# Prologue of the attention kernel reordered: first K/V projection, LayerNorm tiles, weight splitting and first scores redistributed over the engines

A Trainium2 kernel in raw Bass, reviewed for correctness before it was run.

## The reference

~~~python
import numpy as np
import jax
import jax.numpy as jnp
def _softmax(x, axis=-1):
    return jax.nn.softmax(x, axis=axis)
def _gelu(x):
    return jax.nn.gelu(x, approximate=True)
def _silu(x):
    return jax.nn.silu(x)
def _sigmoid(x):
    return jax.nn.sigmoid(x)
def _layernorm(x, axis=-1, eps=1e-05):
    m = jnp.mean(x, axis=axis, keepdims=True)
    v = jnp.var(x, axis=axis, keepdims=True)
    return (x - m) / jnp.sqrt(v + eps)
def _scatter_add(tgt, idx, src, axis=0):
    return tgt.at[idx].add(src)
def _segment_sum(src, seg, n):
    return jax.ops.segment_sum(src, seg, n)
kernel_name = 'mk_recurrent_d1_jaxref_r8_622ddb'
def setup_inputs(seed: int=0):
    np.random.seed(seed)
    _w = jnp.asarray
    def _L0_attn_setup():
        import jax, jax.numpy as jnp
        import numpy as np
        import math
        B, S, DM = (1, 256, 512)
        H, HKV, HD = (32, 8, 128)
        EPS = 1e-06
        NEG_INF = -1e+30
        def _alibi_slopes(n_heads: int) -> np.ndarray:
            start = 2 ** (-2 ** (-(math.log2(n_heads) - 3)))
            return np.array([start * start ** i for i in range(n_heads)], dtype=np.float32)
        def _rmsnorm(t, w):
            tf = t.astype(jnp.float32)
            inv = jax.lax.rsqrt(jnp.mean(tf * tf, axis=-1, keepdims=True) + EPS)
            return (tf * inv * w).astype(t.dtype)
        key = jax.random.key(seed)
        ks = jax.random.split(key, 5)
        std = 0.02
        return {'x': jax.random.normal(ks[0], (B, S, DM), dtype=jnp.float32), 'Wq': jax.random.normal(ks[1], (H * HD, DM), dtype=jnp.float32) * std, 'Wk': jax.random.normal(ks[2], (HKV * HD, DM), dtype=jnp.float32) * std, 'Wv': jax.random.normal(ks[3], (HKV * HD, DM), dtype=jnp.float32) * std, 'Wo': jax.random.normal(ks[4], (H * HD, DM), dtype=jnp.float32).T * (std / math.sqrt(2 * 32)), 'q_norm_w': jnp.ones((HD,), dtype=jnp.float32), 'k_norm_w': jnp.ones((HD,), dtype=jnp.float32)}
    _L0_attn_in = _L0_attn_setup()
    def _L0_ffn_setup():
        import jax, jax.numpy as jnp
        import numpy as np
        GROUP_SIZE = 128
        def dequantize(imatrix, scales, zeros, group_size, out_dtype):
            rs = jnp.repeat(scales, group_size, axis=0)
            rz = jnp.repeat(zeros, group_size, axis=0)
            return ((imatrix.astype(rs.dtype) - rz.astype(rs.dtype)) * rs).astype(out_dtype)
        key = jax.random.key(seed)
        ks = jax.random.split(key, 10)
        H, I, G = (512, 1792, GROUP_SIZE)
        B, S = (4, 256)
        x = jax.random.normal(ks[0], (B, S, H), dtype=jnp.float32)
        gate_w = jax.random.randint(ks[1], (H, I), 0, 16, dtype=jnp.int32)
        gate_z = jax.random.randint(ks[2], (H // G, I), 0, 16, dtype=jnp.int32)
        gate_s = jax.random.uniform(ks[3], (H // G, I), dtype=jnp.float32) * 0.01
        up_w = jax.random.randint(ks[4], (H, I), 0, 16, dtype=jnp.int32)
        up_z = jax.random.randint(ks[5], (H // G, I), 0, 16, dtype=jnp.int32)
        up_s = jax.random.uniform(ks[6], (H // G, I), dtype=jnp.float32) * 0.01
        down_w = jax.random.randint(ks[7], (I, H), 0, 16, dtype=jnp.int32)
        down_z = jax.random.randint(ks[8], (I // G, H), 0, 16, dtype=jnp.int32)
        down_s = jax.random.uniform(ks[9], (I // G, H), dtype=jnp.float32) * 0.01
        return {'x': x, 'gate_w': gate_w, 'gate_z': gate_z, 'gate_s': gate_s, 'up_w': up_w, 'up_z': up_z, 'up_s': up_s, 'down_w': down_w, 'down_z': down_z, 'down_s': down_s}
    _L0_ffn_in = _L0_ffn_setup()
    _d = {'L0_attn_x': _L0_attn_in['x'], 'L0_attn_Wq': _L0_attn_in['Wq'], 'L0_attn_Wk': _L0_attn_in['Wk'], 'L0_attn_Wv': _L0_attn_in['Wv'], 'L0_attn_Wo': _L0_attn_in['Wo'], 'L0_attn_q_norm_w': _L0_attn_in['q_norm_w'], 'L0_attn_k_norm_w': _L0_attn_in['k_norm_w'], 'L0_ffn_gate_w': _L0_ffn_in['gate_w'], 'L0_ffn_gate_z': _L0_ffn_in['gate_z'], 'L0_ffn_gate_s': _L0_ffn_in['gate_s'], 'L0_ffn_up_w': _L0_ffn_in['up_w'], 'L0_ffn_up_z': _L0_ffn_in['up_z'], 'L0_ffn_up_s': _L0_ffn_in['up_s'], 'L0_ffn_down_w': _L0_ffn_in['down_w'], 'L0_ffn_down_z': _L0_ffn_in['down_z'], 'L0_ffn_down_s': _L0_ffn_in['down_s']}
    _x0 = _d['L0_attn_x']
    _d['L0_attn_x'] = jax.random.normal(jax.random.fold_in(jax.random.key(seed), 1), (1, 1024, 512), dtype=_x0.dtype)
    del _x0
    return _d
def reference(L0_attn_x, L0_attn_Wq, L0_attn_Wk, L0_attn_Wv, L0_attn_Wo, L0_attn_q_norm_w, L0_attn_k_norm_w, L0_ffn_gate_w, L0_ffn_gate_z, L0_ffn_gate_s, L0_ffn_up_w, L0_ffn_up_z, L0_ffn_up_s, L0_ffn_down_w, L0_ffn_down_z, L0_ffn_down_s):
    def _L0_attn_ref(x, Wq, Wk, Wv, Wo, q_norm_w, k_norm_w):
        import jax, jax.numpy as jnp
        import numpy as np
        import math
        B, S, DM = (1, 256, 512)
        H, HKV, HD = (32, 8, 128)
        EPS = 1e-06
        NEG_INF = -1e+30
        def _alibi_slopes(n_heads: int) -> np.ndarray:
            start = 2 ** (-2 ** (-(math.log2(n_heads) - 3)))
            return np.array([start * start ** i for i in range(n_heads)], dtype=np.float32)
        def _rmsnorm(t, w):
            tf = t.astype(jnp.float32)
            inv = jax.lax.rsqrt(jnp.mean(tf * tf, axis=-1, keepdims=True) + EPS)
            return (tf * inv * w).astype(t.dtype)
        b, s, _ = x.shape
        G = H // HKV
        q = (x @ Wq.T).reshape(b, s, H, HD).transpose(0, 2, 1, 3)
        k = (x @ Wk.T).reshape(b, s, HKV, HD).transpose(0, 2, 1, 3)
        v = (x @ Wv.T).reshape(b, s, HKV, HD).transpose(0, 2, 1, 3)
        q = _rmsnorm(q, q_norm_w)
        k = _rmsnorm(k, k_norm_w)
        qg = q.reshape(b, HKV, G, s, HD)
        scores = jnp.einsum('bkgqd,bksd->bkgqs', qg, k) / math.sqrt(HD)
        slopes = jnp.asarray(_alibi_slopes(H)).reshape(HKV, G)
        pos = jnp.arange(s, dtype=jnp.float32)
        rel = pos[None, :] - pos[:, None]
        bias = jnp.where(rel > 0, NEG_INF, slopes[:, :, None, None] * rel)
        attn = jax.nn.softmax(scores + bias[None], axis=-1)
        out = jnp.einsum('bkgqs,bksd->bkgqd', attn, v)
        out = out.reshape(b, H, s, HD).transpose(0, 2, 1, 3).reshape(b, s, H * HD)
        return out @ Wo.T
    def _L0_ffn_ref(x, gate_w, gate_z, gate_s, up_w, up_z, up_s, down_w, down_z, down_s):
        import jax, jax.numpy as jnp
        import numpy as np
        GROUP_SIZE = 128
        def dequantize(imatrix, scales, zeros, group_size, out_dtype):
            rs = jnp.repeat(scales, group_size, axis=0)
            rz = jnp.repeat(zeros, group_size, axis=0)
            return ((imatrix.astype(rs.dtype) - rz.astype(rs.dtype)) * rs).astype(out_dtype)
        dt = x.dtype
        gate_proj = dequantize(gate_w, gate_s, gate_z, GROUP_SIZE, dt)
        up_proj = dequantize(up_w, up_s, up_z, GROUP_SIZE, dt)
        down_proj = dequantize(down_w, down_s, down_z, GROUP_SIZE, dt)
        gate = jax.nn.silu(jnp.dot(x, gate_proj))
        up = jnp.dot(x, up_proj)
        return jnp.dot(gate * up, down_proj)
    x = L0_attn_x
    xn = _layernorm(x, axis=-1)
    s = _L0_attn_ref(xn, L0_attn_Wq, L0_attn_Wk, L0_attn_Wv, L0_attn_Wo, L0_attn_q_norm_w, L0_attn_k_norm_w)
    g = _silu(_L0_ffn_ref(xn, L0_ffn_gate_w, L0_ffn_gate_z, L0_ffn_gate_s, L0_ffn_up_w, L0_ffn_up_z, L0_ffn_up_s, L0_ffn_down_w, L0_ffn_down_z, L0_ffn_down_s))
    x = x + s * g
    return x
_drawn_inputs = setup_inputs
def setup_inputs(seed=0):
    import zlib
    import numpy as np
    out = dict(_drawn_inputs(seed))
    spreads = {'L0_attn_q_norm_w': (1.0, 0.6), 'L0_attn_k_norm_w': (1.0, 0.6)}
    factors = {'L0_attn_Wq': 8.0,
     'L0_attn_Wk': 8.0,
     'L0_attn_Wv': 5.924,
     'L0_attn_Wo': 5.873,
     'L0_ffn_gate_s': 8.0,
     'L0_ffn_up_s': 8.0,
     'L0_ffn_down_s': 8.0}
    for name, (base, spread) in spreads.items():
        noise = np.random.default_rng([zlib.crc32(name.encode()), seed]).standard_normal(out[name].shape)
        drawn = base * np.exp(spread * noise) if base else spread * noise
        out[name] = jnp.asarray(drawn.astype(out[name].dtype))
    for name, factor in factors.items():
        out[name] = (out[name] * factor).astype(out[name].dtype)
    return out
~~~

## The kernel before

This version passed the check below.

Parts that the change does not touch are left out, as marked.

~~~python
from contextlib import ExitStack
import numpy as np
import concourse.bass as bass
from concourse import mybir
F32 = mybir.dt.float32
F32R = mybir.dt.float32r
I32 = mybir.dt.int32
ALU = mybir.AluOpType
ACT = mybir.ActivationFunctionType
P = 128
TOK, DM = 1024, 512
HEADS, GROUPS, HD = 32, 8, 128
PER = HEADS // GROUPS
HID = 1792
QT = TOK // P
KT = DM // P
IT = HID // P
CH = 512
NC = TOK // CH
CT = CH // P
LN_EPS, RMS_EPS = 1e-5, 1e-6
MASKED = -1e30
ROW = 512
TILES = list(range(QT - 1, -1, -1))
BASE = [P if t == 4 else 0 for t in range(QT)]
CUTS = [[(0, 256)], [(0, 256)], [(0, 384)], [(0, 512)], [(0, 384), (384, 256)], [(0, 512), (512, 256)],
        [(0, 512), (512, 384)], [(0, 512), (512, 512)]]
PBUF = [(0, 1024), (1024, 896), (1920, 768), (2688, 640)]
PBUF_COLS = 3328
STEP = 384
DIAG = [2048 + 1664, 2048]
PT_COLS = 2048 + 1664 + 4 * STEP + STEP
# ... lines 33 to 40 left out
LOTS = [(t, n) for t in TILES for n in range(len(parts(t)))]
PARTS = ["ss0"] + LOTS[:LOTS.index((3, 0))] + ["ss1"] + LOTS[LOTS.index((3, 0)):]
LN_PARTS = QT + 1
# ... lines 44 to 53 left out
PRO = ["kv0", "kv1", "kv2", "kv3", "qc1_0"]
FIRST_KV = (["kv0", "kv1"], ["kv2", "kv3"], [], [])
# ... lines 56 to 68 left out
FIRST, STEADY, LAST = group_order(True, False), group_order(False, False), group_order(False, True)
EPI = ["w1", "w3", "v0_0", "w5", "w7", "w0", "w2", "w4", "w6"]
def split_by_act(name):
    return name[0] in "vq"
class Places:
# ... lines 74 to 91 left out
    def n(self, name, more=1):
        return self.a + (self.order.index(name) + more)
    def hi(self, name):
        i = self.order.index(name)
        return self.b + sum(map(split_by_act, self.order[:i + 1]))
    def bank(self, name):
        return (self.parity + self.order.index(name)) % 2
assert len(STEADY) % 2 == 0
# ... lines 100 to 105 left out
def attention(nc, stack, keep, block, x, wq, wkv, wo, slopes, qkw, mats, down_sc):
    sb = lambda n, shape, dt=F32: stack.enter_context(nc.sbuf_tensor(n, shape, dt))
    sem = lambda n: keep["stack"].enter_context(nc.semaphore(n))
# ... lines 109 to 140 left out
    S, T, O = keep["S"], keep["T"], keep["O"]
    XN_DVE, XN_ACT = (0, 1, 2, 4, 6), (3, 5, 7)
    LN_BANKS = [T[0][:, :], T[1][:, :]] + [S[n // 2][:, n % 2 * CH:(n % 2 + 1) * CH] for n in range(4)]
# ... lines 144 to 161 left out
    SETUP = 6
# ... lines 163 to 167 left out
        a, w = PBUF[idx % 4]
        return pb[:, a:a + (t + 1) * P]
    def pt_lot(pt, t, n):
        k0, m = parts(t)[n]
        c, ql = t // CT, t % CT
        if k0 == 0 and c == 1:
            return pt[:, 0:4 * CH].rearrange("p (k w) -> p k w", w=CH)[:, :, ql * P:(ql + 1) * P]
        a = DIAG[c] + ql * P
        return pt[:, a:a + m * STEP].rearrange("p (k w) -> p k w", w=STEP)[:, :, 0:P]
    @block.sync
    def _(sp):
        for i in range(QT):
            if i == 4:
                sp.dma_start(wkv_in[:, :, :], wkv[0]).then_inc(wkv_ld, 16)
            sp.dma_start(xs[:, i, :], x[i]).then_inc(x_in[i], 16)
        sp.dma_start(wq_in[:, :, :], wq[0]).then_inc(wq_ld, 16)
        sp.dma_start(sl[:, :], slopes).then_inc(tab_in, 16)
        sp.dma_start(qk_w[:, :], qkw).then_inc(tab_in, 16)
        sp.dma_start(wo_in[:, :], wo[0]).then_inc(wo_ld, 16)
        sp.dma_start(keep["dsc"][:, :, :], down_sc).then_inc(keep["dsc_in"], 16)
        def group(g, last=False):
            for j in range(PER):
                h = g * PER + j
                if last and j == 1:
                    sp.wait_ge(v_ready, GROUPS)
                    sp.wait_ge(wkv_split, GROUPS + 1)
                    ffn_load(0)
                if j == 0 and not last:
                    sp.wait_ge(wkv_split, g + 2)
                    sp.dma_start(wkv_in[:, :, :], wkv[g + 1]).then_inc(wkv_ld, 16)
                if not (last and j == PER - 1):
                    sp.wait_ge(wq_split, h + 1)
# ... lines 200 to 216 left out
    def _(pool):
# ... lines 218 to 222 left out
        g_.iota(rel[:, :], pattern=[[1, TOK]], base=-(TOK - P), channel_multiplier=-1,
                allow_small_or_imprecise_dtypes=True).then_inc(setup, 1)
        pool.wait_ge(setup, 5)
        g_.affine_select(out=ident[:, :], in_=ident[:, :], compare_op=ALU.not_equal, fill=1.0, base=0,
                         pattern=[[-1, P]], channel_multiplier=1).then_inc(setup, 1)
        g_.affine_select(out=rel[:, :], in_=rel[:, :], compare_op=ALU.is_ge, fill=MASKED, base=TOK - P,
                         pattern=[[-1, TOK]], channel_multiplier=1).then_inc(setup, 1)
        for c in range(NC):
            a, _, _ = pt_range(c, CT * c + 3)
            for pt in (pt_h, pt_l):
                g_.memset(f(pt[:, a:a + P]), 0.0).then_inc(setup, 1)
        def lo_part(lo, src, hi, hi_done, done, n):
            pool.wait_ge(hi_done, n + 1)
            g_.tensor_tensor(lo, src, f(hi), ALU.subtract).then_inc(done, 1)
        def wq_lo(h):
            lo_part(wq_l[:, :, :], wq_in[:, :, :], wq_h[:, :, :], wq_hi, wq_split, h)
        def wkv_lo(g):
            lo_part(wkv_l[:, :, :], wkv_in[:, :, :], wkv_h[:, :, :], wkv_hi, wkv_split, g + 1)
        def wkv_lo_first():
            lo_part(wkv_l[:, 0:2, :], wkv_in[:, 0:2, :], wkv_h[:, 0:2, :], wkv_hi, wkv_split, 0)
        def wo_lo(h, j):
            lo_part(wo_l[:, j, :], wo_in[:, :], wo_h[:, j, :], wo_hi, wo_split, h)
        def norms(h, c):
            cs = slice(c * CT, (c + 1) * CT)
            n = h * 2 + (1 - c)
            pool.wait_ge(ms_ready, n + 1)
            half = lambda k: cst[:, k:k + 1].to_broadcast([P, CT])
            g_.tensor_tensor(inv[:, cs], ms[:, cs], half(0), ALU.pow).then_inc(root_ready, 1)
            pool.wait_ge(root_ready, n * 2 + 1)
            g_.tensor_tensor(root[:, cs], ms[:, cs], inv[:, cs], ALU.mult).then_inc(root_ready, 1)
            g_.tensor_tensor(ninv[:, cs], inv[:, cs], half(2), ALU.mult).then_inc(coef_ready, 1)
            pool.wait_ge(root_ready, n * 2 + 2)
            slope = sl[:, bass.ds(h, 1)] if not isinstance(h, int) else sl[:, h:h + 1]
            g_.tensor_tensor(coef[:, cs], root[:, cs], slope.to_broadcast([P, CT]),
                             ALU.mult).then_inc(coef_ready, 1)
        def bias(h, idx):
            t = TILES[idx]
# ... lines 260 to 269 left out
            g_.tensor_tensor(pbuf(idx, t), rel[:, TOK - w:TOK], coef[:, t:t + 1].to_broadcast([P, w]),
                             ALU.mult).then_inc(bias_ready, 1)
        def k_inv(g, c):
            cs = slice(c * CT, (c + 1) * CT)
# ... lines 274 to 276 left out
        def k_norm(g, c):
# ... lines 278 to 280 left out
            g_.tensor_tensor(kv[:, cs, 0:HD], kv[:, cs, 0:HD],
                             kinv[:, cs].rearrange("p (k o) -> p k o", o=1).to_broadcast([P, CT, HD]),
                             ALU.mult).then_inc(kn_ready, 1)
        def ln_rows(n):
            ts = slice(2 * n, 2 * n + 2)
            pool.wait_ge(ln_var, n + 1)
            g_.tensor_tensor(rstd[:, ts], var_e[:, ts], cst[:, 0:1].to_broadcast([P, 2]), ALU.pow).then_inc(ln_rstd, 1)
            pool.wait_ge(ln_rstd, n + 1)
            if n > 0:
                i = 2 * n + 1
                g_.tensor_scalar(shift[:, i:i + 1], mv[:, i, 0:1], rstd[:, i:i + 1], -1.0, ALU.mult,
                                 ALU.mult).then_inc(ln_shift, 1)
        pool.wait_ge(setup, SETUP + 5)
        ln_rows(0)
        ln_rows(1)
        wkv_lo_first()
        ln_rows(2)
        wq_lo(0)
        ln_rows(3)
        k_inv(0, 0)
        k_inv(0, 1)
        pool.wait_ge(tab_in, 32)
        norms(0, 1)
        pool.wait_ge(bias_ready, 1)
        bias(0, 1)
        def group(g, kind):
            at = Places(kind, g)
            last = kind == "last"
            for j in range(PER):
                h = g * PER + j
                more = not (last and j == PER - 1)
                bias(h, 2)
                bias(h, 3)
                if j == 0 and not last and kind != "first":
# ... lines 315 to 326 left out
                if last and j == 2:
                    for k in ffn_in:
                        pool.wait_ge(ffn_diff[k], 1)
                        g_.tensor_tensor(ffn_f[k], ffn_f[k], ffn_in[k][2], ALU.mult).then_inc(ffn_scaled[k], 1)
                if last and j == 3:
                    for k in ffn_in:
                        pool.wait_ge(ffn_hi[k], 1)
                        g_.tensor_tensor(keep["w0_l"][:, slot[k]], ffn_f[k], f(keep["w0_h"][:, slot[k]]),
                                         ALU.subtract).then_inc(ffn_ready[k], 1)
                bias(h, 7)
                if j == PER - 1 and not last:
# ... lines 338 to 347 left out
    def _(act):
        a_ = nc.scalar
        def lot(h, t, n):
            m = parts(t)[n][1]
            act.wait_ge(tr_ready, part_no(h, (t, n)) + 1)
            bank = T[place_in_head(h, (t, n)) % 2]
            a_.activation(pt_lot(pt_h, t, n), bank[:, 0:m * P].rearrange("p (k w) -> p k w", w=P),
                          ACT.Copy).then_inc(tr_hi, 1)
        def lots(h, t):
            for n in range(len(parts(t))):
                lot(h, t, n)
        def exp(h, idx):
            t = TILES[idx]
            act.wait_ge(logits_ready, h * QT + (idx + 1))
            a_.activation(pbuf(idx, t), pbuf(idx, t), ACT.Exp, bias=low[:, idx:idx + 1], scale=-1.0,
                          accum_out=rsum[:, idx:idx + 1]).then_inc(exps_ready, 1)
        def q_hi(at, name):
            cs = slice(CH * (name[2] == "1"), CH * (name[2] == "1") + CH)
            act.wait_ge(out_ready, at.n(name))
            a_.activation(q_h[:, cs], O[at.bank(name)][:, :], ACT.Copy)
            a_.activation(sq[:, cs], O[at.bank(name)][:, :], ACT.Square).then_inc(out_hi, 1)
        def v_hi(at, name, j):
            cs = slice(CH * (name[1] == "1"), CH * (name[1] == "1") + CH)
            act.wait_ge(out_ready, at.n(name))
            a_.activation(oT_h[:, j, cs], O[at.bank(name)][:, :], ACT.Copy).then_inc(out_hi, 1)
        def k_squares(at, names, g):
            for name in names:
                act.wait_ge(out_free, at.n(name))
                for k in (2 * int(name[2]), 2 * int(name[2]) + 1):
                    if not (isinstance(g, int) and g * QT + k == 0):
                        act.wait_ge(kss_ready, g * QT + k)
                    a_.activation(junk[:, :], kv[:, k, 0:HD], ACT.Square,
                                  accum_out=kss[:, k:k + 1]).then_inc(kss_ready, 1)
        def wq_hi_part(h):
            act.wait_ge(wq_ld, h * 16 + 16)
            a_.activation(wq_h[:, :, :], wq_in[:, :, :], ACT.Copy).then_inc(wq_hi, 1)
        def wkv_hi_part(g):
            act.wait_ge(wkv_ld, g * 16 + 16)
            a_.activation(wkv_h[:, :, :], wkv_in[:, :, :], ACT.Copy).then_inc(wkv_hi, 1)
        def kT_hi_part(g, cs):
            a_.activation(kT_h[:, cs], S[0][:, cs], ACT.Copy, scale=qk[:, 0:1]).then_inc(kt_hi, 1)
        def wo_hi_part(h, j):
            act.wait_ge(wo_ld, h * 16 + 16)
            a_.activation(wo_h[:, j, :], wo_in[:, :], ACT.Copy).then_inc(wo_hi, 1)
        pro = Places("pro")
        def ln_hi(tiles):
            for i in tiles:
                act.wait_ge(tr_ready, i + 1)
                a_.activation(xh[:, :, i * P:(i + 1) * P], LN_BANKS[i % 6].rearrange("p (k w) -> p k w", w=P),
                              ACT.Copy).then_inc(tr_hi, 1)
        def ln_rows(i):
            act.wait_ge(ln_shift, XN_ACT.index(i) + 1)
            a_.activation(xs[:, i, :], xs[:, i, :], ACT.Identity, bias=shift[:, i:i + 1],
                          scale=rstd[:, i:i + 1]).then_inc(xn_by_act, 1)
        ln_hi(range(0, 1))
        act.wait_ge(wkv_ld, 16)
        for n in range(2):
            ks = slice(2 * n, 2 * n + 2)
            a_.activation(wkv_h[:, ks, :], wkv_in[:, ks, :], ACT.Copy).then_inc(wkv_hi, 1)
        ln_hi(range(1, 2))
        ln_rows(3)
        ln_hi(range(2, 4))
        wq_hi_part(0)
        ln_rows(5)
        ln_hi(range(4, 6))
        k_squares(pro, ["kv0"], 0)
        ln_rows(7)
        ln_hi(range(6, 8))
        k_squares(pro, ["kv1", "kv2", "kv3"], 0)
        act.wait_ge(qk_ready, 1)
        act.wait_ge(kt_ready, 1)
        kT_hi_part(0, slice(0, CH))
        wkv_hi_part(1)
        q_hi(pro, "qc1_0")
        def group(g, kind):
            at = Places(kind, g)
            if kind != "first":
                act.wait_ge(kt_ready, g + 2)
                kT_hi_part(g, slice(0, TOK))
            for j in range(PER):
                h = g * PER + j
                more = not (kind == "last" and j == PER - 1)
                prev = not (kind == "first" and j == 0)
                if prev:
                    lots(h - 1, 1)
# ... lines 433 to 437 left out
                if kind == "first" and j == 0:
                    act.wait_ge(kt_ready, 2)
                    kT_hi_part(0, slice(CH, TOK))
                q_hi(at, f"qc0_{j}")
# ... lines 442 to 452 left out
                if j == 0:
                    a_.activation(v_h[:, :, :], kv[:, :, HD:2 * HD], ACT.Copy).then_inc(v_hi_done, 1)
                lot(h, 5, 0)
                exp(h, 3)
# ... lines 457 to 474 left out
                if kind == "last" and j == 2:
                    for k in ffn_in:
                        act.wait_ge(ffn_scaled[k], 1)
                        a_.activation(keep["w0_h"][:, slot[k]], ffn_f[k], ACT.Copy).then_inc(ffn_hi[k], 1)
        group(0, "first")
        for g in range(1, GROUPS - 1):
# ... lines 481 to 486 left out
    def _(dve):
        v_ = nc.vector
        def ln_stats(tiles):
            for i in tiles:
                dve.wait_ge(x_in[i], 16)
                v_.bn_stats(stats[:, i, :], xs[:, i, :]).then_inc(ln_st, 1)
        def ln_variance(n):
            for i in (2 * n, 2 * n + 1):
                dve.wait_ge(ln_st, i + 1)
# ... lines 496 to 498 left out
            v_.tensor_scalar(var_e[:, ts], mv[:, ts, 1], LN_EPS, None, ALU.add).then_inc(ln_var, 1)
        def ln_lo(tiles):
            for i in tiles:
                dve.wait_ge(tr_hi, i + 1)
                cs = slice(i * P, (i + 1) * P)
                v_.tensor_tensor(xl[:, :, cs], LN_BANKS[i % 6].rearrange("p (k w) -> p k w", w=P),
                                 f(xh[:, :, cs]), ALU.subtract).then_inc(tr_lo, 1)
        v_.memset(f(pt_h[:, 0:P + CH]), 0.0).then_inc(warm, 1)
        def ln_rows(i):
            dve.wait_ge(ln_rstd, i // 2 + 1)
            v_.tensor_scalar(xs[:, i, :], xs[:, i, :], mv[:, i, 0:1], rstd[:, i:i + 1], ALU.subtract,
                             ALU.mult).then_inc(xn_by_dve, 1)
        def first_kv_copy(n):
            dve.wait_ge(out_ready, pro.n(f"kv{n}"))
            v_.tensor_copy(kv[:, 2 * n:2 * n + 2, :], O[pro.bank(f"kv{n}")][:, :].rearrange("p (k w) -> p k w", w=2 * HD)
                           ).then_inc(out_free, 1)
        pro = Places("pro")
        ln_stats(range(0, 2))
        ln_variance(0)
        ln_stats(range(2, 3))
        ln_rows(0)
        ln_rows(1)
        ln_stats(range(3, 4))
        ln_variance(1)
        ln_lo(range(0, 1))
        dve.wait_ge(wkv_hi, 2)
        v_.tensor_tensor(wkv_l[:, 2:4, :], wkv_in[:, 2:4, :], f(wkv_h[:, 2:4, :]), ALU.subtract).then_inc(wkv_split, 1)
        ln_lo(range(1, 2))
        ln_rows(2)
        ln_stats(range(4, 5))
        ln_lo(range(2, 4))
        ln_stats(range(5, 6))
        ln_variance(2)
        first_kv_copy(0)
        ln_rows(4)
        ln_stats(range(6, 8))
        ln_variance(3)
        ln_lo(range(4, 6))
        ln_rows(6)
        first_kv_copy(1)
        ln_lo(range(6, 8))
        dve.wait_ge(tab_in, 32)
        v_.tensor_tensor(qk[:, :], qk_w[:, 0:1], qk_w[:, 1:2], ALU.mult).then_inc(qk_ready, 1)
        def lot(h, t, n):
            m = parts(t)[n][1]
            dve.wait_ge(tr_hi, hi_no(h, (t, n)) + 1)
            bank = T[place_in_head(h, (t, n)) % 2]
            v_.tensor_tensor(pt_lot(pt_l, t, n), bank[:, 0:m * P].rearrange("p (k w) -> p k w", w=P),
                             f(pt_lot(pt_h, t, n)), ALU.subtract).then_inc(tr_lo, 1)
        def lots(h, t):
            for n in range(len(parts(t))):
                lot(h, t, n)
        def logits(h, idx):
            t = TILES[idx]
            n = h * QT + (idx + 1)
            dve.compute_val(n)
            dve.wait_ge(setup, SETUP + 5)
            dve.wait_ge(bias_ready, n)
            dve.wait_ge(scores_ready, n)
            v_.tensor_tensor_reduce(out=pbuf(idx, t), in0=S[idx % 2][:, BASE[t]:BASE[t] + (t + 1) * P],
                                    in1=pbuf(idx, t), scale=ninv[:, t:t + 1], scalar=3e38, op0=ALU.add,
                                    op1=ALU.min, accum_out=low[:, idx:idx + 1]).then_inc(logits_ready, 1)
        def normalise(h, idx):
            dve.wait_ge(exps_ready, h * QT + (idx + 1))
# ... lines 563 to 567 left out
        def q_lo(at, name):
            cs = slice(CH * (name[2] == "1"), CH * (name[2] == "1") + CH)
            dve.wait_ge(out_hi, at.hi(name))
            v_.tensor_tensor(q_l[:, cs], O[at.bank(name)][:, :], f(q_h[:, cs]), ALU.subtract).then_inc(out_free, 1)
        def v_lo(at, name, j):
            cs = slice(CH * (name[1] == "1"), CH * (name[1] == "1") + CH)
            dve.wait_ge(out_hi, at.hi(name))
            v_.tensor_tensor(oT_l[:, j, cs], O[at.bank(name)][:, :], f(oT_h[:, j, cs]),
                             ALU.subtract).then_inc(out_free, 1)
        def mean_sq(h, c, part, bank):
            cs = slice(c * CT, (c + 1) * CT)
            n = h * 2 + (2 - c)
# ... lines 580 to 582 left out
            dve.wait_ge(tr_lo, part + 1)
            v_.tensor_scalar(ms[:, cs], ssum[:, cs], HD * RMS_EPS, None, ALU.add).then_inc(ms_ready, 1)
        def kv_copy(at, names, g):
            for name in names:
                k = 2 * int(name[2])
                dve.wait_ge(v_ready, g)
                dve.wait_ge(out_ready, at.n(name))
                v_.tensor_copy(kv[:, k:k + 2, :], O[at.bank(name)][:, :].rearrange("p (k w) -> p k w", w=2 * HD)
                               ).then_inc(out_free, 1)
        def k_mean_sq(g, c):
            cs = slice(c * CT, (c + 1) * CT)
            dve.wait_ge(kss_ready, g * QT + (c + 1) * CT)
            v_.tensor_scalar(kms[:, cs], kss[:, cs], 1.0 / HD, RMS_EPS, ALU.mult, ALU.add).then_inc(kms_ready, 1)
        def kT_lo_part(cs):
            v_.scalar_tensor_tensor(out=kT_l[:, cs], in0=S[0][:, cs], scalar=qk[:, 0:1], in1=f(kT_h[:, cs]),
                                    op0=ALU.mult, op1=ALU.subtract).then_inc(kt_lo, 1)
        def project(at, name, unit, begin=False):
            m, c = divmod(unit, NC)
            dst = sT[:, m, c * CH:(c + 1) * CH]
            dve.wait_ge(out_ready, at.n(name))
            if begin:
                v_.tensor_copy(dst, O[at.bank(name)][:, :]).then_inc(out_free, 1)
            else:
                v_.tensor_tensor(dst, O[at.bank(name)][:, :], dst, ALU.add).then_inc(out_free, 1)
        def first_k_norm(c):
            dve.wait_ge(kinv_ready, c + 1)
            for k in range(c * CT, (c + 1) * CT):
                ins = v_.tensor_scalar(kv[:, k, 0:HD], kv[:, k, 0:HD], kinv[:, k:k + 1], None, ALU.mult)
            ins.then_inc(kn_ready, 1)
        k_mean_sq(0, 0)
        first_kv_copy(2)
        first_k_norm(0)
        first_kv_copy(3)
        dve.wait_ge(kt_hi, 1)
        kT_lo_part(slice(0, CH))
        k_mean_sq(0, 1)
        dve.wait_ge(wkv_hi, 3)
        v_.tensor_tensor(wkv_l[:, :, :], wkv_in[:, :, :], f(wkv_h[:, :, :]), ALU.subtract).then_inc(wkv_split, 1)
        first_k_norm(1)
        q_lo(pro, "qc1_0")
        mean_sq(0, 1, QT, T[1])
        def group(g, kind):
            at = Places(kind, g)
            last = kind == "last"
            if kind != "first":
                normalise(g * PER - 1, 7)
                dve.wait_ge(kt_hi, g + 2)
                kT_lo_part(slice(0, TOK))
            for j in range(PER):
                h = g * PER + j
                nx = (j + 1) % PER
# ... lines 634 to 715 left out
                if last and j == 1:
                    for k, (w_i, z_i, _) in ffn_in.items():
                        dve.wait_ge(ffn_ld[k], 48)
                        v_.tensor_tensor(ffn_f[k], w_i, z_i, ALU.subtract).then_inc(ffn_diff[k], 1)
        group(0, "first")
        for g in range(1, GROUPS - 1):
# ... lines 722 to 730 left out
        for name, k in zip(EPI[3:], (None, "gate", "up", None, None, None)):
            project(epi, name, int(name[1]))
            if k is not None:
                dve.wait_ge(ffn_ld[k], 2 * 48)
                dve.wait_ge(ffn_ready[k], 1)
                v_.tensor_tensor(ffn_f[k], ffn_in[k][0], ffn_in[k][1], ALU.subtract).then_inc(ffn_diff[k], 1)
    @block.tensor
    def _(pe):
# ... lines 739 to 748 left out
        def take(at, name):
            first2 = at.order is PRO and at.order.index(name) < 2
            if not first2:
                pe.wait_ge(out_free, at.n(name, more=-1))
            return O[at.bank(name)]
        def lot(h, t, n):
# ... lines 755 to 760 left out
            for k in range(m):
                ins = nc.tensor.transpose(bank[:, k * P:(k + 1) * P],
                                          pbuf(idx, t)[:, (k0 + k) * P:(k0 + k + 1) * P], ident[:, :])
            ins.then_inc(tr_ready, 1)
        def lots(h, t):
            for n in range(len(parts(t))):
                lot(h, t, n)
        def scores(h, idx):
# ... lines 769 to 772 left out
            qs = slice(t * P, (t + 1) * P)
            cuts = CUTS[t]
            for q, last in ((q_h, False), (q_l, True)):
                for k0, w in cuts:
                    out = bank[:, BASE[t] + k0:BASE[t] + k0 + w]
                    if not last:
                        mm(out, q[:, qs], kT_h[:, k0:k0 + w], start=True, stop=False)
                        mm(out, q[:, qs], kT_l[:, k0:k0 + w], start=False, stop=False)
                    else:
                        ins = mm(out, q[:, qs], kT_h[:, k0:k0 + w], start=False, stop=True)
            ins.then_inc(scores_ready, 1)
        pro = Places("pro")
        def first_scores():
            qs = slice(TOK - P, TOK)
            for k0 in range(0, TOK, CH):
                pe.wait_ge(kt_lo, k0 // CH + 1)
                ks = slice(k0, k0 + CH)
                mm(S[0][:, ks], q_h[:, qs], kT_h[:, ks], start=True, stop=False)
                mm(S[0][:, ks], q_h[:, qs], kT_l[:, ks], start=False, stop=False)
            pe.wait_ge(out_free, pro.n("qc1_0"))
            for k0 in range(0, TOK, CH):
                ks = slice(k0, k0 + CH)
                ins = mm(S[0][:, ks], q_l[:, qs], kT_h[:, ks], start=False, stop=True)
            ins.then_inc(scores_ready, 1)
        def values(at, name, h, wait, between=None):
            c = int(name[1])
            out = take(at, name)
            last_t = c * CT
            pe.wait_ge(tr_lo, part_no(h, last_lot(last_t)) + 1)
            if wait is not None:
                pe.wait_ge(v_ready, wait)
            n = CT * (c + 1)
            for kt in range(n):
                a, w, q0 = pt_range(c, kt)
                o = out[:, q0:q0 + w]
                for i, (v, pt) in enumerate(((v_h, pt_h), (v_h, pt_l), (v_l, pt_h))):
                    ins = mm(o, v[:, kt, :], pt[:, a:a + w], start=(kt + i == 0), stop=(kt == n - 1 and i == 2))
                    for work in (between or {}).get(3 * kt + i + 1, ()):
                        work()
            ins.then_inc(out_ready, 1)
        def q_proj(at, name, h, between=None):
            c = int(name[2])
            out = take(at, name)
            pe.wait_ge(wq_split, h + 1)
            cs = slice(c * CH, (c + 1) * CH)
            products(out[:, :], [(wq_h[:, k, :], wq_l[:, k, :], xh[:, k, cs], xl[:, k, cs]) for k in range(KT)],
                     between).then_inc(out_ready, 1)
        def squares(hi, c, part, bank):
            pe.wait_ge(out_hi, hi)
            pe.wait_ge(tr_lo, part - 1)
            for k in range(CT):
                a = (c * CT + k) * P
                ins = nc.tensor.transpose(bank[:, k * P:(k + 1) * P], sq[:, a:a + P], ident[:, :])
            ins.then_inc(tr_ready, 1)
        def kv_proj(at, name, g, between=None):
            out = take(at, name)
            pe.wait_ge(wkv_split, g + 2)
            for i in range(2):
                if at.order is PRO:
                    pe.wait_ge(tr_lo, 2 * int(name[2]) + i + 1)
                a = (2 * int(name[2]) + i) * P
                ins = products(out[:, i * 2 * HD:(i + 1) * 2 * HD],
                               [(xh[:, k, a:a + P], xl[:, k, a:a + P], wkv_h[:, k, :], wkv_l[:, k, :])
                                for k in range(KT)], between, i * 3 * KT)
            ins.then_inc(out_ready, 1)
        def k_transposes(tiles):
            for k in tiles:
                ins = nc.tensor.transpose(S[0][:, k * P:(k + 1) * P], kv[:, k, 0:HD], ident[:, :])
            ins.then_inc(kt_ready, 1)
        def first_k_transposes(c):
            pe.wait_ge(kn_ready, c + 1)
            k_transposes(range(c * CT, (c + 1) * CT))
        def project(at, name, unit, h0, j0, outputs):
            m, c = divmod(unit, NC)
            out = take(at, name)
            pe.wait_ge(wo_split, h0 + 2)
            pe.wait_ge(out_free, outputs)
            ms_, cs = slice(m * P, (m + 1) * P), slice(c * CH, (c + 1) * CH)
            products(out[:, :], [(wo_h[:, j, ms_], wo_l[:, j, ms_], oT_h[:, j, cs], oT_l[:, j, cs])
                                 for j in (j0, j0 + 1)]).then_inc(out_ready, 1)
        def idle_matmuls(n):
            for _ in range(n):
                mm(O[1][:, :], pt_h[:, 0:P], pt_h[:, P:P + CH], start=True, stop=True)
        def ln_transposes(i):
            if i in XN_DVE:
                pe.wait_ge(xn_by_dve, XN_DVE.index(i) + 1)
            else:
                pe.wait_ge(xn_by_act, XN_ACT.index(i) + 1)
            if i >= 6:
                pe.wait_ge(tr_lo, i - 5)
            for k in range(KT):
                ins = nc.tensor.transpose(LN_BANKS[i % 6][:, k * P:(k + 1) * P],
                                          xs[:, i, k * P:(k + 1) * P], ident[:, :])
            ins.then_inc(tr_ready, 1)
        def first_kv0():
            out = O[pro.bank("kv0")]
            for i in range(2):
                pe.wait_ge(tr_lo, i + 1)
                o, ts = out[:, i * 2 * HD:(i + 1) * 2 * HD], slice(i * P, (i + 1) * P)
                for k in range(KT):
                    if i == 0 and k % 2 == 0:
                        pe.wait_ge(wkv_hi, k // 2 + 1)
                    mm(o, xh[:, k, ts], wkv_h[:, k, :], start=(k == 0), stop=False)
                    mm(o, xl[:, k, ts], wkv_h[:, k, :], start=False, stop=False)
                if i == 1:
                    ln_transposes(2)
                pe.wait_ge(wkv_split, 2)
                for k in range(KT):
                    ins = mm(o, xh[:, k, ts], wkv_l[:, k, :], start=False, stop=(k == KT - 1))
            ins.then_inc(out_ready, 1)
            ln_transposes(3)
        pe.wait_ge(warm, 1)
        idle_matmuls(11)
        pe.wait_ge(setup, SETUP + 5)
        ln_transposes(0)
        ln_transposes(1)
        idle_matmuls(4)
        first_kv0()
        for n in (1, 2):
            kv_proj(pro, f"kv{n}", 0, {8: [lambda n=n: ln_transposes(2 * n + 2)], 16: [lambda n=n: ln_transposes(2 * n + 3)]})
        kv_proj(pro, "kv3", 0)
        pe.wait_ge(tr_lo, QT)
        q_proj(pro, "qc1_0", 0, {4: [lambda: first_k_transposes(0)]})
        def group(g, kind):
            at = Places(kind, g)
            last = kind == "last"
            if kind == "first":
                q_proj(at, "qc0_0", 0, {8: [lambda: squares(pro.hi("qc1_0"), 1, QT, T[1])]})
                kv_proj(at, "kv0", 1, {2: [lambda: first_k_transposes(1)], 12: [first_scores]})
            else:
                pe.wait_ge(kn_ready, NC * (g + 1))
                pe.wait_ge(logits_ready, g * (PER * QT) - 1)
                k_transposes(range(QT))
            for j in range(PER):
                h = g * PER + j
                nx = (j + 1) % PER
                more = not (last and j == PER - 1)
                prev = not (kind == "first" and j == 0)
                def w_unit(n, h=h, j=j):
                    if kind == "first" and j < 2:
                        return
# ... lines 914 to 923 left out
                if j == 0 and prev:
                    pe.wait_ge(kt_lo, g + 2)
                    scores(h, 0)
                if j == 0:
# ... lines 928 to 995 left out
def ffn(nc, stack, keep, block, last_pv, outputs, xT, mats, outT):
    sb = lambda n, shape, dt=F32: stack.enter_context(nc.sbuf_tensor(n, shape, dt))
    sem = lambda n: stack.enter_context(nc.semaphore(n))
    xh, xl = keep["xh"], keep["xl"]
    sT = keep["s"][:, :].rearrange("p (m n) -> p m n", m=KT)
    KIND = ("gate", "up", "down")
# ... lines 1002 to 1018 left out
    UNITS = KT * NC
    UNIT = [(m, c) for c in range(NC) for m in range(KT)]
    LAST = [(i, u) for half in (range(0, 4), range(4, 8)) for i in (IT - 2, IT - 1) for u in half]
    POOL_UNITS = 6
# ... lines 1023 to 1033 left out
    LOADS = {"gate": 3, "up": 3, "down": 2}
    @block.sync
    def _(sp):
        def load(k, i, first=False):
            if not first:
                sp.wait_ge(w_ready[k], i)
            sp.dma_start(staged[k][0], mats[k][0][i]).then_inc(ld[k], 16)
            sp.dma_start(staged[k][1], mats[k][1][i].to_broadcast([P, CH])).then_inc(ld[k], 16)
            if k != "down":
                sp.dma_start(staged[k][2], mats[k][2][i].to_broadcast([P, CH])).then_inc(ld[k], 16)
        sp.wait_ge(out_ready, last_pv)
        load("down", 0, first=True)
        sp.wait_ge(out_free, outputs)
        sp.dma_start(xt[:, :, :], xT).then_inc(xt_in, 16)
        load("down", 1)
# ... lines 1049 to 1059 left out
    def _(pool):
        g_ = nc.gpsimd
        def scale(k, i):
            pool.wait_ge(w_diff[k], i + 1)
            g_.tensor_tensor(w_f[k], w_f[k], staged[k][2], ALU.mult).then_inc(w_scaled[k], 1)
        def weights(k, i, b):
            pool.wait_ge(w_hi[k], i + 1)
# ... lines 1067 to 1288 left out
def program(nc, x, xT, wq, wkv, wo, slopes, qkw, gate, up, down, down_sc, outT):
    with ExitStack() as keep_stack:
        keep_stack.enter_context(nc.sbuf_tensor("front", [P, 224], F32))
        keep = {
            "xh": keep_stack.enter_context(nc.sbuf_tensor("xh", [P, KT, TOK], F32R)),
            "xl": keep_stack.enter_context(nc.sbuf_tensor("xl", [P, KT, TOK], F32R)),
            "s": keep_stack.enter_context(nc.sbuf_tensor("s_acc", [P, KT * TOK], F32)),
        }
        keep["stack"] = keep_stack
        keep["stage"] = keep_stack.enter_context(nc.sbuf_tensor("stage", [P, 6 * CH], F32))
        for n in ("w0_h", "w0_l"):
            keep[n] = keep_stack.enter_context(nc.sbuf_tensor(n, [P, 2 * CH], F32R))
        keep["dsc"] = keep_stack.enter_context(nc.sbuf_tensor("dsc", [P, IT, KT], F32))
        keep_stack.enter_context(nc.sbuf_tensor("pad", [P, ROW - IT * KT], F32))
        keep["dsc_in"] = keep_stack.enter_context(nc.semaphore("dsc_in"))
        for k in ("gate", "up", "down"):
            for n in ("ld", "diff", "scaled", "w_hi", "w_ready"):
                keep[f"{k}_{n}"] = keep_stack.enter_context(nc.semaphore(f"{k}_{n}"))
        keep["out_ready"] = keep_stack.enter_context(nc.semaphore("out_ready"))
        for n, cols in (("S", 2 * CH), ("T", CH), ("O", CH)):
            keep[n] = [keep_stack.enter_context(nc.psum_tensor(f"{n}{i}", [P, cols], F32)) for i in range(2)]
        keep["gate_ready"], keep["out_free"] = (keep_stack.enter_context(nc.semaphore(n)) for n in ("gate_ready", "out_free"))
# ... lines 1311 to 1318 left out
def kernel(**inputs):
# ... lines 1320 to 1344 left out
    d = {n: nc.dram_tensor(f"in_{n}", v.shape, mybir.dt.from_np(v.dtype), kind="ExternalInput").ap()
         for n, v in arrays.items()}
    outT = nc.dram_tensor("outT", (P, KT, TOK), F32, kind="ExternalOutput").ap()
# ... lines 1348 to 1354 left out
~~~

## The change

The change shortens the start of the attention phase. The first K/V weights are loaded and rounded earlier. ScalarE copies the first three K/V projections out of PSUM, and squares the last one straight from PSUM. GpSimd takes all of the low-part weight subtractions, which frees VectorE for LayerNorm. On TensorE the LayerNorm transposes, the second half of the K transposes and the two halves of the first score tile move to places where their inputs should already be ready.

~~~diff
--- before.py
+++ after.py
@@ -176,9 +176,9 @@
         return pt[:, a:a + m * STEP].rearrange("p (k w) -> p k w", w=STEP)[:, :, 0:P]
     @block.sync
     def _(sp):
         for i in range(QT):
-            if i == 4:
+            if i == 2:
                 sp.dma_start(wkv_in[:, :, :], wkv[0]).then_inc(wkv_ld, 16)
             sp.dma_start(xs[:, i, :], x[i]).then_inc(x_in[i], 16)
         sp.dma_start(wq_in[:, :, :], wq[0]).then_inc(wq_ld, 16)
         sp.dma_start(sl[:, :], slopes).then_inc(tab_in, 16)
@@ -237,10 +237,11 @@
         def wq_lo(h):
             lo_part(wq_l[:, :, :], wq_in[:, :, :], wq_h[:, :, :], wq_hi, wq_split, h)
         def wkv_lo(g):
             lo_part(wkv_l[:, :, :], wkv_in[:, :, :], wkv_h[:, :, :], wkv_hi, wkv_split, g + 1)
-        def wkv_lo_first():
-            lo_part(wkv_l[:, 0:2, :], wkv_in[:, 0:2, :], wkv_h[:, 0:2, :], wkv_hi, wkv_split, 0)
+        def wkv_lo_first(n):
+            ks = slice(2 * n, 2 * n + 2)
+            lo_part(wkv_l[:, ks, :], wkv_in[:, ks, :], wkv_h[:, ks, :], wkv_hi, wkv_split, n)
         def wo_lo(h, j):
             lo_part(wo_l[:, j, :], wo_in[:, :], wo_h[:, j, :], wo_hi, wo_split, h)
         def norms(h, c):
             cs = slice(c * CT, (c + 1) * CT)
@@ -291,15 +292,17 @@
                 g_.tensor_scalar(shift[:, i:i + 1], mv[:, i, 0:1], rstd[:, i:i + 1], -1.0, ALU.mult,
                                  ALU.mult).then_inc(ln_shift, 1)
         pool.wait_ge(setup, SETUP + 5)
         ln_rows(0)
+        wkv_lo_first(0)
+        wkv_lo_first(1)
         ln_rows(1)
-        wkv_lo_first()
         ln_rows(2)
         wq_lo(0)
         ln_rows(3)
         k_inv(0, 0)
         k_inv(0, 1)
+        wkv_lo(1)
         pool.wait_ge(tab_in, 32)
         norms(0, 1)
         pool.wait_ge(bias_ready, 1)
         bias(0, 1)
@@ -398,27 +401,41 @@
         def ln_rows(i):
             act.wait_ge(ln_shift, XN_ACT.index(i) + 1)
             a_.activation(xs[:, i, :], xs[:, i, :], ACT.Identity, bias=shift[:, i:i + 1],
                           scale=rstd[:, i:i + 1]).then_inc(xn_by_act, 1)
-        ln_hi(range(0, 1))
+        def first_kv_copy(n):
+            act.wait_ge(out_ready, pro.n(f"kv{n}"))
+            a_.activation(kv[:, 2 * n:2 * n + 2, :], O[pro.bank(f"kv{n}")][:, :].rearrange("p (k w) -> p k w", w=2 * HD),
+                          ACT.Copy).then_inc(out_free, 1)
+        def last_kv_squares():
+            act.wait_ge(out_ready, pro.n("kv3"))
+            for i, k in enumerate((6, 7)):
+                act.wait_ge(kss_ready, k)
+                a_.activation(junk[:, :], O[pro.bank("kv3")][:, i * 2 * HD:i * 2 * HD + HD], ACT.Square,
+                              accum_out=kss[:, k:k + 1]).then_inc(kss_ready, 1)
         act.wait_ge(wkv_ld, 16)
         for n in range(2):
             ks = slice(2 * n, 2 * n + 2)
             a_.activation(wkv_h[:, ks, :], wkv_in[:, ks, :], ACT.Copy).then_inc(wkv_hi, 1)
-        ln_hi(range(1, 2))
+        ln_hi(range(0, 2))
         ln_rows(3)
         ln_hi(range(2, 4))
         wq_hi_part(0)
+        first_kv_copy(0)
         ln_rows(5)
         ln_hi(range(4, 6))
         k_squares(pro, ["kv0"], 0)
+        first_kv_copy(1)
+        k_squares(pro, ["kv1"], 0)
         ln_rows(7)
         ln_hi(range(6, 8))
-        k_squares(pro, ["kv1", "kv2", "kv3"], 0)
+        first_kv_copy(2)
+        k_squares(pro, ["kv2"], 0)
+        last_kv_squares()
+        wkv_hi_part(1)
         act.wait_ge(qk_ready, 1)
         act.wait_ge(kt_ready, 1)
         kT_hi_part(0, slice(0, CH))
-        wkv_hi_part(1)
         q_hi(pro, "qc1_0")
         def group(g, kind):
             at = Places(kind, g)
             if kind != "first":
@@ -507,39 +524,32 @@
         def ln_rows(i):
             dve.wait_ge(ln_rstd, i // 2 + 1)
             v_.tensor_scalar(xs[:, i, :], xs[:, i, :], mv[:, i, 0:1], rstd[:, i:i + 1], ALU.subtract,
                              ALU.mult).then_inc(xn_by_dve, 1)
-        def first_kv_copy(n):
-            dve.wait_ge(out_ready, pro.n(f"kv{n}"))
-            v_.tensor_copy(kv[:, 2 * n:2 * n + 2, :], O[pro.bank(f"kv{n}")][:, :].rearrange("p (k w) -> p k w", w=2 * HD)
+        def last_kv_copy():
+            dve.wait_ge(kss_ready, QT)
+            dve.wait_ge(out_free, pro.n("kv2"))
+            v_.tensor_copy(kv[:, 6:8, :], O[pro.bank("kv3")][:, :].rearrange("p (k w) -> p k w", w=2 * HD)
                            ).then_inc(out_free, 1)
         pro = Places("pro")
         ln_stats(range(0, 2))
         ln_variance(0)
-        ln_stats(range(2, 3))
         ln_rows(0)
         ln_rows(1)
-        ln_stats(range(3, 4))
+        ln_stats(range(2, 4))
         ln_variance(1)
         ln_lo(range(0, 1))
-        dve.wait_ge(wkv_hi, 2)
-        v_.tensor_tensor(wkv_l[:, 2:4, :], wkv_in[:, 2:4, :], f(wkv_h[:, 2:4, :]), ALU.subtract).then_inc(wkv_split, 1)
+        ln_rows(2)
         ln_lo(range(1, 2))
-        ln_rows(2)
-        ln_stats(range(4, 5))
+        ln_stats(range(4, 6))
+        ln_variance(2)
         ln_lo(range(2, 4))
-        ln_stats(range(5, 6))
-        ln_variance(2)
-        first_kv_copy(0)
         ln_rows(4)
-        ln_stats(range(6, 8))
+        ln_stats(range(6, 7))
+        ln_lo(range(4, 6))
+        ln_stats(range(7, 8))
         ln_variance(3)
-        ln_lo(range(4, 6))
         ln_rows(6)
-        first_kv_copy(1)
-        ln_lo(range(6, 8))
-        dve.wait_ge(tab_in, 32)
-        v_.tensor_tensor(qk[:, :], qk_w[:, 0:1], qk_w[:, 1:2], ALU.mult).then_inc(qk_ready, 1)
         def lot(h, t, n):
             m = parts(t)[n][1]
             dve.wait_ge(tr_hi, hi_no(h, (t, n)) + 1)
             bank = T[place_in_head(h, (t, n)) % 2]
@@ -605,21 +615,22 @@
             else:
                 v_.tensor_tensor(dst, O[at.bank(name)][:, :], dst, ALU.add).then_inc(out_free, 1)
         def first_k_norm(c):
             dve.wait_ge(kinv_ready, c + 1)
+            dve.wait_ge(out_free, pro.n(f"kv{2 * c + 1}"))
             for k in range(c * CT, (c + 1) * CT):
                 ins = v_.tensor_scalar(kv[:, k, 0:HD], kv[:, k, 0:HD], kinv[:, k:k + 1], None, ALU.mult)
             ins.then_inc(kn_ready, 1)
         k_mean_sq(0, 0)
-        first_kv_copy(2)
+        dve.wait_ge(tab_in, 32)
+        v_.tensor_tensor(qk[:, :], qk_w[:, 0:1], qk_w[:, 1:2], ALU.mult).then_inc(qk_ready, 1)
+        ln_lo(range(6, 8))
         first_k_norm(0)
-        first_kv_copy(3)
+        k_mean_sq(0, 1)
+        last_kv_copy()
+        first_k_norm(1)
         dve.wait_ge(kt_hi, 1)
         kT_lo_part(slice(0, CH))
-        k_mean_sq(0, 1)
-        dve.wait_ge(wkv_hi, 3)
-        v_.tensor_tensor(wkv_l[:, :, :], wkv_in[:, :, :], f(wkv_h[:, :, :]), ALU.subtract).then_inc(wkv_split, 1)
-        first_k_norm(1)
         q_lo(pro, "qc1_0")
         mean_sq(0, 1, QT, T[1])
         def group(g, kind):
             at = Places(kind, g)
@@ -781,20 +792,17 @@
                     else:
                         ins = mm(out, q[:, qs], kT_h[:, k0:k0 + w], start=False, stop=True)
             ins.then_inc(scores_ready, 1)
         pro = Places("pro")
-        def first_scores():
-            qs = slice(TOK - P, TOK)
-            for k0 in range(0, TOK, CH):
-                pe.wait_ge(kt_lo, k0 // CH + 1)
-                ks = slice(k0, k0 + CH)
-                mm(S[0][:, ks], q_h[:, qs], kT_h[:, ks], start=True, stop=False)
-                mm(S[0][:, ks], q_h[:, qs], kT_l[:, ks], start=False, stop=False)
+        def first_scores(n):
+            qs, ks = slice(TOK - P, TOK), slice(n * CH, (n + 1) * CH)
+            pe.wait_ge(kt_lo, n + 1)
+            mm(S[0][:, ks], q_h[:, qs], kT_h[:, ks], start=True, stop=False)
+            mm(S[0][:, ks], q_h[:, qs], kT_l[:, ks], start=False, stop=False)
             pe.wait_ge(out_free, pro.n("qc1_0"))
-            for k0 in range(0, TOK, CH):
-                ks = slice(k0, k0 + CH)
-                ins = mm(S[0][:, ks], q_l[:, qs], kT_h[:, ks], start=False, stop=True)
-            ins.then_inc(scores_ready, 1)
+            ins = mm(S[0][:, ks], q_l[:, qs], kT_h[:, ks], start=False, stop=True)
+            if n == 1:
+                ins.then_inc(scores_ready, 1)
         def values(at, name, h, wait, between=None):
             c = int(name[1])
             out = take(at, name)
             last_t = c * CT
@@ -869,37 +877,35 @@
             for i in range(2):
                 pe.wait_ge(tr_lo, i + 1)
                 o, ts = out[:, i * 2 * HD:(i + 1) * 2 * HD], slice(i * P, (i + 1) * P)
                 for k in range(KT):
-                    if i == 0 and k % 2 == 0:
-                        pe.wait_ge(wkv_hi, k // 2 + 1)
                     mm(o, xh[:, k, ts], wkv_h[:, k, :], start=(k == 0), stop=False)
                     mm(o, xl[:, k, ts], wkv_h[:, k, :], start=False, stop=False)
-                if i == 1:
-                    ln_transposes(2)
-                pe.wait_ge(wkv_split, 2)
+                ln_transposes(2 + i)
                 for k in range(KT):
+                    if i == 0 and k % 2 == 0:
+                        pe.wait_ge(wkv_split, k // 2 + 1)
                     ins = mm(o, xh[:, k, ts], wkv_l[:, k, :], start=False, stop=(k == KT - 1))
             ins.then_inc(out_ready, 1)
-            ln_transposes(3)
         pe.wait_ge(warm, 1)
         idle_matmuls(11)
         pe.wait_ge(setup, SETUP + 5)
         ln_transposes(0)
         ln_transposes(1)
         idle_matmuls(4)
         first_kv0()
-        for n in (1, 2):
-            kv_proj(pro, f"kv{n}", 0, {8: [lambda n=n: ln_transposes(2 * n + 2)], 16: [lambda n=n: ln_transposes(2 * n + 3)]})
+        kv_proj(pro, "kv1", 0, {12: [lambda: ln_transposes(4)], 14: [lambda: ln_transposes(5)]})
+        kv_proj(pro, "kv2", 0, {18: [lambda: ln_transposes(6)], 22: [lambda: ln_transposes(7)]})
         kv_proj(pro, "kv3", 0)
         pe.wait_ge(tr_lo, QT)
         q_proj(pro, "qc1_0", 0, {4: [lambda: first_k_transposes(0)]})
         def group(g, kind):
             at = Places(kind, g)
             last = kind == "last"
             if kind == "first":
-                q_proj(at, "qc0_0", 0, {8: [lambda: squares(pro.hi("qc1_0"), 1, QT, T[1])]})
-                kv_proj(at, "kv0", 1, {2: [lambda: first_k_transposes(1)], 12: [first_scores]})
+                q_proj(at, "qc0_0", 0, {5: [lambda: first_k_transposes(1)],
+                                        9: [lambda: squares(pro.hi("qc1_0"), 1, QT, T[1])]})
+                kv_proj(at, "kv0", 1, {2: [lambda: first_scores(0)], 8: [lambda: first_scores(1)]})
             else:
                 pe.wait_ge(kn_ready, NC * (g + 1))
                 pe.wait_ge(logits_ready, g * (PER * QT) - 1)
                 k_transposes(range(QT))
~~~

## The check

The check is the build for the chip, then a run in the instruction-level simulator with its race detector on. The run must end, and the outputs must be finite and agree with the reference within bounds. The ways it can end:

A. it passes
B. a data race: two accesses to the same memory (SBUF, PSUM or DRAM) that nothing orders, a PSUM bank conflict among them
C. a semaphore race: a wait that different increments can meet, or an increment or clear that is not ordered with a wait and can change what the wait sees
D. deadlock or hang: instructions wait on each other for ever, whether the build finds the cycle, the simulator stops, or the run times out
E. NaN or inf turns up in an output or on the way
F. wrong values: finite, but they differ from the reference by more than the check allows
G. a read of memory that was never written or still holds another tile's data, or an access out of bounds
H. the build refuses the kernel: no space, an operand or instruction that the hardware rules do not allow, or a check of the builder such as low-precision accumulation
I. the chip stops the program with an error

## The review, before the run

**Removed wait on `wkv_hi` (least trusted place).** `first_kv0` now reads `wkv_h` after only `pe.wait_ge(tr_lo, i + 1)`. ScalarE writes both halves of `wkv_h` before `ln_hi(range(0, 2))`. The chain is therefore `wkv_h` writes, `tr_hi` 1, `ln_lo` on VectorE, `tr_lo` 1, TensorE. It relies on ScalarE completing in order. The old code already relies on that in `q_hi`, where only the `Square` increments `out_hi` but `q_h` is covered too.

**`wkv_split`.** GpSimd alone now increments it: 1 and 2 from `wkv_lo_first(0)` and `(1)`, then 3 from `wkv_lo(1)`, which waits for `wkv_hi` 3. TensorE waits for 1 (k 0, 1) and 2 (k 2, 3), then 2 for kv1 to kv3, then 3 for group 1. Sync waits for 2 before overwriting `wkv_in`. All counts agree.

**Reuse of `wkv_l` and `wkv_h`.**
- `wkv_lo(1)` follows `k_inv(0, 1)`, which needs the second `k_mean_sq`, so `kss_ready` 8, so `last_kv_squares`, so `out_ready` 4. TensorE has then finished kv3.
- `wkv_hi_part(1)` follows that same `out_ready` wait on ScalarE.

**`out_free` from two engines.** ScalarE gives 1, 2 and 3. `last_kv_copy` waits for `pro.n("kv2")` = 3 before VectorE gives 4, and `q_lo` gives 5. The `take` waits are 1, 2 and 3 for kv2, kv3 and qc1_0, then 4 and 5 for the next two outputs. No increment can stand in for another.

**Bank O[1] with kv3.** ScalarE squares it and VectorE copies it. The Trainium skill's PSUM page says two engines on one bank and quadrant collide, even if both only read. `dve.wait_ge(kss_ready, QT)` separates them. qc0_0 overwrites the bank only after `out_free` 4.

**`kv` readers.**
- `first_k_norm` waits for `out_free` 2 or 4, which covers the ScalarE writes and VectorE's own copy.
- ScalarE no longer waits for `out_free` 4 before it copies `v_h`. It does wait for `kt_ready` 2, which follows `kn_ready` 2 and so `last_kv_copy`.
- `kss_ready` still totals 8, and the PSUM slices `i * 2 * HD` to `+ HD` are the K columns of tiles 6 and 7.

**Deadlock trace.**
- kv0 needs tiles 0 and 1, plus `xn_by_dve` 3 and `xn_by_act` 1. VectorE reaches `ln_rows(2)` after `ln_lo(0)`, and ScalarE reaches `ln_rows(3)` after `ln_hi` 0 and 1.
- kv1 embeds transposes 4 and 5. ScalarE's `first_kv_copy(0)` needs only `out_ready` 1, so `ln_rows(5)` is reachable.
- kv2 needs `tr_lo` 6 and `out_free` 1. Its transpose 7 needs `ln_rows(7)`, behind the kv1 copy and so `out_ready` 2.
- kv3 needs `tr_lo` 8, behind `k_mean_sq(0, 0)`, so `kss_ready` 4 from kv0 and kv1 only.
- qc1_0 needs `kn_ready` 1. qc0_0 needs `kn_ready` 2, which VectorE now gives before it waits on `kt_hi`.
- Squares need `out_hi` 1, after `kt_ready` 1 and `out_ready` 5. No cycle appears.

**S[0].** K transposes 4 to 7 can now write columns 512 to 1023 while ScalarE and VectorE read columns 0 to 511. These are separate 2 KiB banks. Each half of `first_scores` waits for its own `kt_lo`. `scores_ready` comes from the last matmul of half 1, and half 0 precedes it on TensorE.

**Accumulation.** Embedded transposes and score matmuls target banks other than the open O group. The two halves of an O bank are still accumulated one after the other.

**`between` keys.** 5, 9, 12, 14, 18 and 22 lie within 12 or 24 matmuls. `products` is not shown, but the `i * 3 * KT` offset and old keys such as 4, 8 and 16 imply a count per matmul.

**Other orders.** `XN_DVE` stays 0, 1, 2, 4, 6 and `XN_ACT` stays 3, 5, 7. `ln_st`, `ln_var`, `tr_ready`, `tr_hi` and `tr_lo` stay in tile order, with squares ninth on `tr_ready` and `tr_lo`. `qk` reaches its readers through `qk_ready` and then `kt_hi`.

**Numerics.** The PSUM to fp32 copies move engine, and the products are the same.

The remaining doubt is hidden code: buffer aliasing, and the group bodies on VectorE and ScalarE.

A 87%, B 5%, C 2%, D 3%, E 0.5%, F 1%, G 0.5%, H 0.5%, I 0.5%.

Forecast: A.

## The result

The version passed the check. It also gave the right result on a Trainium2 chip.

## An earlier try

An earlier version of this change failed with a data race:

~~~text
PsumBankConflict: PSUM bank conflict (core 0): Activation READ(O1) and the earlier DVE READ(O1) both use PSUM bank 7, partitions 0-31, and nothing orders them: the earlier instruction is DVE instruction #41 and engine Activation is only synchronized with DVE instructions through #36. Two engines may not access one 2048-byte PSUM bank within the same 32-partition quadrant at the same time, reads included and whether or not their bytes overlap (here partitions 0-127 on DVE and 0-127 on Activation): the bank is one single-ported RAM per partition and the hardware does not arbitrate. On trn2 the NEFF runs to completion and NRT reports TRAINIUM_NC_ERROR_TYPE_PSUM_COLLISION (NRT_EXEC_COMPLETED_WITH_ERR, code 1004), a colliding read can return corrupted data and a colliding Activation or DVE write is mostly dropped; measured for every pairing of a PE write, an Activation read or write and a DVE read or write in one block, clean across quadrants and across banks. Order the two with a semaphore wait, or put them on different banks. (neuron-cc's scheduler fences such pairs, in a pass concourse does not run; Tile serializes the accesses to each PSUM bank.)
[cut]
~~~

From that version to this one:

~~~diff
--- before.py
+++ after.py
@@ -520,20 +520,20 @@
                 cs = slice(i * P, (i + 1) * P)
                 v_.tensor_tensor(xl[:, :, cs], LN_BANKS[i % 6].rearrange("p (k w) -> p k w", w=P),
                                  f(xh[:, :, cs]), ALU.subtract).then_inc(tr_lo, 1)
         v_.memset(f(pt_h[:, 0:P + CH]), 0.0).then_inc(warm, 1)
         def ln_rows(i):
             dve.wait_ge(ln_rstd, i // 2 + 1)
             v_.tensor_scalar(xs[:, i, :], xs[:, i, :], mv[:, i, 0:1], rstd[:, i:i + 1], ALU.subtract,
                              ALU.mult).then_inc(xn_by_dve, 1)
         def last_kv_copy():
+            dve.wait_ge(kss_ready, QT)
             dve.wait_ge(out_free, pro.n("kv2"))
-            dve.wait_ge(out_ready, pro.n("kv3"))
             v_.tensor_copy(kv[:, 6:8, :], O[pro.bank("kv3")][:, :].rearrange("p (k w) -> p k w", w=2 * HD)
                            ).then_inc(out_free, 1)
         pro = Places("pro")
         ln_stats(range(0, 2))
         ln_variance(0)
         ln_rows(0)
         ln_rows(1)
         ln_stats(range(2, 4))
         ln_variance(1)
@@ -610,28 +610,29 @@
             m, c = divmod(unit, NC)
             dst = sT[:, m, c * CH:(c + 1) * CH]
             dve.wait_ge(out_ready, at.n(name))
             if begin:
                 v_.tensor_copy(dst, O[at.bank(name)][:, :]).then_inc(out_free, 1)
             else:
                 v_.tensor_tensor(dst, O[at.bank(name)][:, :], dst, ALU.add).then_inc(out_free, 1)
         def first_k_norm(c):
             dve.wait_ge(kinv_ready, c + 1)
+            dve.wait_ge(out_free, pro.n(f"kv{2 * c + 1}"))
             for k in range(c * CT, (c + 1) * CT):
                 ins = v_.tensor_scalar(kv[:, k, 0:HD], kv[:, k, 0:HD], kinv[:, k:k + 1], None, ALU.mult)
             ins.then_inc(kn_ready, 1)
         k_mean_sq(0, 0)
         dve.wait_ge(tab_in, 32)
         v_.tensor_tensor(qk[:, :], qk_w[:, 0:1], qk_w[:, 1:2], ALU.mult).then_inc(qk_ready, 1)
         ln_lo(range(6, 8))
         first_k_norm(0)
+        k_mean_sq(0, 1)
         last_kv_copy()
-        k_mean_sq(0, 1)
         first_k_norm(1)
         dve.wait_ge(kt_hi, 1)
         kT_lo_part(slice(0, CH))
         q_lo(pro, "qc1_0")
         mean_sq(0, 1, QT, T[1])
         def group(g, kind):
             at = Places(kind, g)
             last = kind == "last"
             if kind != "first":
@@ -895,19 +896,18 @@
         kv_proj(pro, "kv1", 0, {12: [lambda: ln_transposes(4)], 14: [lambda: ln_transposes(5)]})
         kv_proj(pro, "kv2", 0, {18: [lambda: ln_transposes(6)], 22: [lambda: ln_transposes(7)]})
         kv_proj(pro, "kv3", 0)
         pe.wait_ge(tr_lo, QT)
         q_proj(pro, "qc1_0", 0, {4: [lambda: first_k_transposes(0)]})
         def group(g, kind):
             at = Places(kind, g)
             last = kind == "last"
             if kind == "first":
-                pe.wait_ge(kss_ready, QT)
                 q_proj(at, "qc0_0", 0, {5: [lambda: first_k_transposes(1)],
                                         9: [lambda: squares(pro.hi("qc1_0"), 1, QT, T[1])]})
                 kv_proj(at, "kv0", 1, {2: [lambda: first_scores(0)], 8: [lambda: first_scores(1)]})
             else:
                 pe.wait_ge(kn_ready, NC * (g + 1))
                 pe.wait_ge(logits_ready, g * (PER * QT) - 1)
                 k_transposes(range(QT))
             for j in range(PER):
                 h = g * PER + j
~~~

## Why

**O[1], the bank that holds kv3, is decided by the earlier try.** ScalarE's `last_kv_squares` and VectorE's `last_kv_copy` both read this bank. In the earlier try the copy waited for `out_free` 3 and `out_ready` 4. The squares wait for the same `out_ready` 4, so nothing put one reader before the other. The detector reported `Activation READ(O1) and the earlier DVE READ(O1)` with "nothing orders them", although both accesses only read.

The present version opens the copy with `dve.wait_ge(kss_ready, QT)`. `kss_ready` reaches 8 only when the second square completes. `k_mean_sq(0, 1)`, now ahead of the copy on VectorE, waits for the same 8. Either alone would order the pair; the runs do not separate them.

**Overwriting O[1].** The earlier try had TensorE wait for `kss_ready` before `q_proj(at, "qc0_0", ...)`. That wait could go because `kss_ready` 8 now precedes the copy, the copy gives `out_free` 4, and `take` waits for 4. Dropping it without moving the squares ahead of the copy would have let TensorE write under a ScalarE read (not run).

**`kv` tiles 6 and 7 on VectorE.** `last_kv_copy` writes them and `first_k_norm(1)` rewrites them in place. Their squares come from PSUM, so the chain from `kss_ready` to `kinv_ready` says nothing about the copy. With `k_mean_sq(0, 1)` moved ahead of the copy, the added `dve.wait_ge(out_free, pro.n(f"kv{2 * c + 1}"))`, here 4, is the explicit order between the two. The Trainium skill's page on VectorE says that VectorE's pipeline drain does not make a read after a write on that engine safe. The version without this line was run only with the other instruction order, and its report was the bank conflict, so no run tests the line alone.

**`out_free` with two producers.** ScalarE gives 1 to 3. VectorE gives 4 only after `dve.wait_ge(out_free, pro.n("kv2"))`. In this version `kss_ready` 8 already implies it, because ScalarE's kv2 squares wait for `out_free` 3 before they raise `kss_ready` past 4. In the earlier try, where the copy's only other wait was `out_ready` 4, the copy's increment could have stood in for ScalarE's third without it (not run).

**`wkv_h` without its old wait.** ScalarE rounds both halves before `ln_hi(range(0, 2))`. TensorE's `tr_lo` 1 therefore follows `tr_hi` 1, which follows the rounding. Had `ln_hi(range(0, 1))` stayed first with the TensorE wait gone, `wkv_h` could have been read too early (not run).

**Second use of `wkv_h` and `wkv_l`.** `wkv_hi_part(1)` follows `last_kv_squares`, which waits for `out_ready` 4, so kv3 has finished reading. `wkv_lo(1)` waits for `wkv_hi` 3 and so inherits that order.

**No cycle.** On VectorE, `ln_lo(range(6, 8))` stands before `k_mean_sq(0, 1)`. kv3 needs `tr_lo` 8 and the squares need kv3. With those two swapped, VectorE would wait for squares that wait for its own later work (not run).

**Numbers.** In `first_kv0` each half of the O bank finishes its low-part products before the next half starts, and the transposes between them go to `LN_BANKS`. The Trainium skill's PSUM page says that a group's first matmul clears the accumulate bits of its whole bank on the quadrants it writes. Delaying half 0's low products past the start of half 1 would thus lose its partial sum (not run).

**Not settled.** Only one slip was run. The left-out lines of the group bodies and of `k_inv` are vouched for only by the passing check and the right result on the chip.

## On a chip

This version gave the right result on a Trainium2 chip, so little is left open beyond other timings: a right result does not by itself prove the order of any pair. For O[1] the tool message says that the chip does not arbitrate, runs to the end with code 1004 and can return corrupted reads, so the semaphore order in the code is what protects it.

## The review in hindsight

The forecast was right. The deciding step was on O[1]: it noted that two engines collide on one bank "even if both only read", and closed the point with "`dve.wait_ge(kss_ready, QT)` separates them". That is the line that the earlier try lacked. It also saw that `out_free` 4 covers VectorE's own copy, which matters because the squares of tiles 6 and 7 no longer pass through `kv`.

Three small remarks remain; none makes a step of the review wrong. It gave "least trusted place" to the `wkv_hi` wait, while the earlier try broke on the shared bank. It named only the copy's own `kss_ready` wait as the separation, although `k_mean_sq(0, 1)` just before the copy waits for the same count. For `wkv_l` it went through `k_inv(0, 1)`, whose body is mostly left out above. Printed lines give a shorter chain: `wkv_lo(1)` waits for `wkv_hi` 3, and ScalarE gives that only after its `out_ready` 4 wait.

## What to carry to other kernels

When a second engine starts to read a PSUM bank that another engine already evacuates, a wait by each on the producer is not enough: the two readers need an order between themselves. When a statistic is taken from the PSUM source instead of from the SBUF copy, check again every consumer of the copy, because the statistic's semaphore no longer shows that the copy is done. When a wait is dropped, name the chain of increments that replaces it.
